# A change to a kernel

A Trainium2 kernel in raw Bass. Each change is traced through the code before it is run; then its result is given, and at the end why.

## The inputs

From the reference program:

~~~python
kernel_name = 'mk_sandwich_d1_jaxref_r4_2c6490'
~~~

The reference program's inputs, by name, type and shape:

~~~text
L0_attn_hidden_states: float32 [2, 2048, 512]
L0_attn_Wq: float32 [2048, 512]
L0_attn_bq: float32 [2048]
L0_attn_Wk: float32 [512, 512]
L0_attn_bk: float32 [512]
L0_attn_Wv: float32 [512, 512]
L0_attn_bv: float32 [512]
L0_attn_Wo: float32 [512, 2048]
L0_ffn_wg: float32 [32, 512]
L0_ffn_w1: float32 [32, 512, 192]
L0_ffn_v1: float32 [32, 512, 192]
L0_ffn_w2: float32 [32, 192, 512]
~~~

## The kernel

This version passes the check below. Parts that the changes do not touch are left out, as marked.

~~~python
import concourse.bass as bass
from concourse import mybir
from contextlib import ExitStack
BATCH, SEQ, HID = 2, 2048, 512
HEADS, KV_HEADS, HEAD_DIM = 16, 4, 128
EXPERTS, TOP_K, FFN = 32, 8, 192
P = 128
TOKENS = BATCH * SEQ
TILES = TOKENS // P
BATCH_TILES = SEQ // P
KC = HID // P
GROUP = HEADS // KV_HEADS
CHUNKS = HEADS // GROUP
# ... lines 14 to 29 stand in the diff
PIECES = [(k * UP, UP) for k in range(KC)] + [(W13, HID), (W13 + HID, HID)]
FRING = 8
XRING = 14
FOUT = 4
# ... lines 34 to 40 stand in the diff
    with ctx:
        def sb(name, shape, dt=f32):
            return ctx.enter_context(nc.sbuf_tensor(name, shape, dt))
        def sem(name):
            return ctx.enter_context(nc.semaphore(name))
        def wait(eng, s, v):
            if not (isinstance(v, int) and v <= 0):
                eng.wait_ge(s, v)
        def stand(eng):
            eng.sem_inc(s_stood, 1)
# ... lines 51 to 59 left out
        XH, XL, SH, SL = [t[:, :].rearrange("p (i k n) -> p i k n", i=2, k=KC) for t in (XHF, XLF, SHF, SLF)]
        RAW = sb("RAW", [P, RAW_N])
        raw2 = [RAW[:, 1024 * i:1024 * (i + 1)] for i in range(2)]
        XF = sb("X", [P, 2 * HID])
        X = XF[:, :].rearrange("p (i n) -> p i n", i=2)
        XN = sb("XN", [P, HID])
        LATE = sb("LATE", [P, RAW_N])
        XRES = LATE[:, 0:2 * HID].rearrange("p (i n) -> p i n", i=2)
        row = LATE[:, 2 * HID:4 * HID].rearrange("p (i n) -> p i n", i=2)
        ksum1 = LATE[:, 4 * HID:5 * HID]
        BIG = sb("BIG", [P, 4112])
# ... lines 71 to 79 left out
        on = BIG[:, 3584:4096]
        XR, SG, HX, TAIL = 0, 2 * ROW, 2 * ROW + 2 * FFN, ROW - W_COL
        WR = HX + 4 * P
# ... lines 83 to 89 stand in the diff
        kvs0 = sb("kvs0", [P, KV_HEADS * (HEAD_DIM + 1)])
        kvs1 = sb("kvs1", [P, KV_HEADS * (HEAD_DIM + 1)])
# ... lines 92 to 95 left out
        ident = sb("ident", [P, P])
# ... lines 97 to 100 left out
        iota_e = sb("iota_e", [P, EXPERTS])
        carry = sb("carry", [P, EXPERTS])
# ... lines 103 to 107 left out
        mhalf = sb("mhalf", [P, 1])
# ... lines 109 to 112 left out
        lg = sb("lg", [P, EXPERTS])
        mx8 = sb("mx8", [P, TOP_K])
# ... lines 115 to 140 stand in the diff
        fn = BIG[:, 0:4096].rearrange("p (r j n) -> p r j n", r=FOUT, j=2)
        n = FRING * 2
        fbs = XRES[:, 0, 0:6 * n].rearrange("p (r j n) -> p r j n", r=FRING, j=2)
# ... lines 144 to 150 stand in the diff
        pq, pst, po = bank[1:3], bank[3:5], bank[5:7]
        et, eu, eh, ed = bank[0:2], bank[2:4], bank[4:6], bank[6:8]
        ET, EU, EH, ED = 0, 2 * HID, 4 * HID, 6 * HID
        raws = [RAW, LATE]
        s_stood = sem("stood")
        s_const, s_consts2, s_bias, s_wg = sem("const"), sem("const_pool"), sem("bias_loaded"), sem("wg_loaded")
        s_zero, s_zeroed, s_tz = sem("zero_ready"), sem("sum_zeroed"), sem("spare_rows_zeroed")
        s_raw = [sem("raw_loaded0"), sem("raw_loaded1")]
        s_whi, s_wlo = sem("weights_high"), sem("weights_low")
# ... lines 160 to 174 left out
        s_rt, s_x2t, s_lgt, s_lg, s_mx, s_nmx, s_ix, s_ixf = (sem("x2_transposed"), sem("x2t"), sem("logits"), sem("lg"),
                                                              sem("mx8"), sem("negmax"), sem("ix8"), sem("ixf"))
        s_oh, s_msk, s_ex, s_rank, s_rk = sem("one_hot"), sem("mask"), sem("ex"), sem("rank_done"), sem("rank")
        s_wun, s_wsum, s_wrec, s_wd, s_pf, s_pos = (sem("w_raw"), sem("w_sum"), sem("w_rec"), sem("w_row"),
# ... lines 179 to 190 stand in the diff
        s_add = [sem("e_added0"), sem("e_added1")]
        s_fl, s_fx = [sem(f"f_loaded{r}") for r in range(FRING)], sem("f_x2_loaded")
# ... lines 193 to 209 left out
        def run_b(eng, body):
            for lo, hi in B_PLAN:
                if hi - lo > 7:
                    pairs_of(lo, hi, eng, lambda t, s, b=lo // BATCH_TILES: body(t, s, b))
                else:
                    for t in range(lo, hi):
                        body(t, t % 2, min(t // BATCH_TILES, 1))
        def live(t, lag=0):
            return not isinstance(t, int) or 0 <= t - lag < TILES
# ... lines 219 to 226 stand in the diff
                for q in range(WSETS):
                    one(r * WSETS + q, q)
            for e in range(EXPERTS - WSETS, EXPERTS):
                total = one(e, e % WSETS)
# ... lines 231 to 299 stand in the diff
            def load(f, r):
                sp.dma_start(fa[:, r, :, :], acc_dram[bass.ds(f * PAIR, PAIR), :].rearrange("(j p) n -> p j n", p=P)).then_inc(s_fl[r], 16)
# ... lines 302 to 314 left out
        def moe_pe(pe):
            pe.sem_inc(s_T, 2)
            pe.sem_inc(s_U, 1)
            pe.sem_inc(s_H, 1)
            pe.sem_inc(s_D, 1)
            pe.wait_ge(s_cmp, 1)
# ... lines 321 to 328 stand in the diff
                last.then_inc(s_T, 1)
# ... lines 330 to 345 left out
            def down(g, s, off):
# ... lines 347 to 352 left out
                nc.tensor.matmul(ed[s], SL[:, s, 1, :], w2x, start=False, stop=False)
# ... lines 354 to 370 stand in the diff
            total = 2 * pairs
            act_t(total - 1, 1)
            down(total - 2, 0, slot_at(total))
            down(total - 1, 1, slot_at(total + 1))
        def moe_act(act):
            act.sem_inc(s_y, 2)
            def weights_high(e, q, i, piece):
                if piece == 0:
                    act.wait_ge(s_ewr[i], (e - i) * 32 + 64)
                src, n = PIECES[piece]
                to = q * WSET + (src if src < W13 else W2H if src == W13 else W2X)
                nc.scalar.activation(WB[:, to:to + n], raws[i][:, src:src + n], ACT.Copy).then_inc(s_ehi, 1)
# ... lines 383 to 390 left out
            def act_high(g, parity):
                act.wait_ge(s_H, g + 3)
                act.wait_ge(s_D, g + 2)
                nc.scalar.activation(SHF[:, at(0, parity, HID, 2 * P)], PS[:, at(EH, parity, HID, 2 * P)], ACT.Copy).then_inc(s_hh, 1)
            def evacuate(g, parity):
# ... lines 396 to 402 stand in the diff
                    weights_high(e, e, e, piece)
# ... lines 404 to 423 stand in the diff
            evacuate(total - 1, 1)
            for p in range(FSTEPS // FRING):
                for r in range(FRING):
# ... lines 427 to 431 left out
                    for j in range(2):
                        last = nc.scalar.activation(fn[:, r % FOUT, j, :], fa[:, r, j, :], ACT.Identity, bias=fnm[:, r, j:j + 1],
                                                    scale=frs[:, r, j:j + 1])
                    last.then_inc(s_fn, 1)
# ... lines 436 to 494 stand in the diff
            done(nc.vector.memset(hx[:, 1, :], 0.0))
            settled()
# ... lines 497 to 501 left out
            def weights_low(e, q, i, piece):
                dve.wait_ge(s_ehi, len(PIECES) * e + piece + 1)
                w = WB[:, q * WSET:(q + 1) * WSET]
                src, n = PIECES[piece]
                if src < W13:
                    low, high, rows = w[:, W13 + src:W13 + src + n], w[:, src:src + n], slice(0, P)
                elif src == W13:
                    low, high, rows = w[:, W2L:W2L + n], w[:, W2H:W2H + n], slice(0, P)
                else:
                    low, high, rows = w[64:P, W2X:W2X + n], w[64:P, W2X:W2X + n], slice(64, P)
                last = nc.vector.tensor_tensor(low, raws[i][rows, src:src + n], high.bitcast(f32), ALU.subtract)
                if piece + 1 == len(PIECES):
                    last.then_inc(s_elo, 1)
# ... lines 515 to 545 left out
            dve.wait_ge(s_T, 3)
            nc.vector.tensor_copy(BIG[:, WR:WR + TAIL], BIG[:, XR + W_COL:XR + ROW]).then_inc(s_wr, 1)
# ... lines 548 to 567 stand in the diff
            add_index(total - 1, 1)
# ... lines 569 to 593 left out
            add(FSTEPS - 2)
            add(FSTEPS - 1)
# ... lines 596 to 602 stand in the diff
                    first = pool.value_load(at_tile[0:1, 1, bass.ds(g + 2, 1)], min_val=0, max_val=MAX_TILES)
                    even, whole = (first + 1) >> 1, first >> 1
# ... lines 605 to 624 left out
        def _(sp):
# ... lines 626 to 675 left out
            def b_body(t, s, b):
# ... lines 677 to 681 left out
                if live(t):
                    if not (isinstance(t, int) and t < 2):
# ... lines 684 to 689 stand in the diff
                b_body(t, t % 2, 0)
            pairs_of(4, 16, sp, lambda t, s: b_body(t, s, 0))
            load_wo(1)
# ... lines 693 to 699 stand in the diff
        def _(pe):
            def split_matmuls(ps, terms, start=True, stop=True, inc=None):
                for i, (w, m) in enumerate(terms):
                    last = nc.tensor.matmul(ps, w, m, start=start and i == 0, stop=stop and i == len(terms) - 1)
# ... lines 704 to 831 left out
        def _(act):
# ... lines 833 to 887 left out
            def b_body(t, s, b):
                fixed = isinstance(t, int)
                for c in range(CHUNKS):
# ... lines 891 to 913 left out
                    if c == 1 and live(t, 2):
                        act.wait_ge(s_2rs, t - 1)
                        nc.scalar.activation(row[:, s, :], XRES[:, s, :], ACT.Identity, bias=nmr[:, 2:3],
# ... lines 917 to 923 stand in the diff
                        nc.scalar.activation(srow[:, 1 - s, 0:HID], row[:, 1 - s, :], ACT.Copy).then_inc(s_srow, 1)
                    if c == 3 and live(t, 1):
# ... lines 926 to 941 left out
        def _(dve):
            nc.vector.memset(ones[:, :], 1.0)
            nc.vector.memset(zero, 0.0).then_inc(s_zero, 1)
# ... lines 945 to 950 stand in the diff
                nc.vector.bn_stats(bst[:, slot, :], src).then_inc(s_stats, 1)
# ... lines 952 to 1014 left out
            def norm_rec(j, i, b, c):
                dve.wait_ge(s_sq, j + 1)
                for h in range(GROUP):
                    cols = slice(h * P, (h + 1) * P)
                    nc.vector.tensor_tensor_reduce(prod[:, cols], e[:, i, cols], ksumb[b][:, c * P:(c + 1) * P], 1.0, ATTN_EPS,
                                                   ALU.mult, ALU.add, nrm[:, h:h + 1]).then_inc(s_red, 1)
                dve.wait_ge(s_red, GROUP * j + GROUP)
# ... lines 1022 to 1028 stand in the diff
                nc.vector.max(mx8[:, :], lg[:, :]).then_inc(s_mx, 1)
                dve.wait_ge(s_mx, t + 1)
# ... lines 1031 to 1037 left out
                nc.vector.tensor_tensor(oh[:, :, :], ixf[:, s, :].rearrange("p (k a) -> p k a", a=1).to_broadcast((P, TOP_K, EXPERTS)),
                                        iota_e[:, :].rearrange("p (a n) -> p a n", a=1).to_broadcast((P, TOP_K, EXPERTS)),
# ... lines 1040 to 1088 stand in the diff
                        dve.wait_ge(s_q, j + 1)
                        nc.vector.tensor_tensor(z[:, i, :], pq[i][:, :], bq[:, c * HID:(c + 1) * HID], ALU.add).then_inc(s_zq, 1)
# ... lines 1091 to 1109 left out
                    if c == 2 and (not fixed or t + 1 < TILES):
# ... lines 1111 to 1116 stand in the diff
                        place(t - 3, 1 - s)
# ... lines 1118 to 1120 left out
        def _(pool):
# ... lines 1122 to 1142 left out
            for s in range(2):
                nc.gpsimd.iota(aidx[:, s:s + 1], [[0, 1]], base=TRASH + s * P, channel_multiplier=1).then_inc(s_pad0, 1)
# ... lines 1145 to 1151 stand in the diff
                rstd(0, s_mv, s_ve, s_rs, u + 1, s_xn)
            pool.wait_ge(s_tz, 16 * (SPARE // P))
# ... lines 1154 to 1161 stand in the diff
                    pool.wait_ge(s_pos, t + 1)
# ... lines 1163 to 1169 stand in the diff
                for c in range(CHUNKS):
                    if c == 0 and live(t, 2):
                        pool.wait_ge(s_on, t - 1)
                        pool.wait_ge(s_xres[s], (t - 2 - s) * 8 + 16)
                        nc.gpsimd.tensor_tensor(XRES[:, s, :], XRES[:, s, :], on, ALU.add).then_inc(s_x2, 1)
                    if c == 0 and (not fixed or t + 1 < TILES):
# ... lines 1176 to 1193 stand in the diff
    import numpy as np
# ... lines 1195 to 1212 left out
    args = [nc.dram_tensor(k, v.shape, mybir.dt.from_np(v.dtype), kind="ExternalInput").ap() for k, v in arrays.items()]
    out = nc.dram_tensor("out", (TOKENS, HID), mybir.dt.float32, kind="ExternalOutput").ap()
    x, wkv, bq, bkv, wq, wo, wg, w13, w2 = args
# ... lines 1216 to 1218 left out
~~~

## The check

Each version is built for the chip and then run in the instruction-level simulator with its race detector on. The run must end, and the outputs must be finite and agree with the reference within bounds. A version can fail by a data race, a semaphore race, a deadlock, NaN or inf, wrong values, a read of memory that it has not written, or a refusal by the build. The simulator fills memory that was never written with NaN and refuses most reads of bytes that still belong to an earlier tile. The race detector takes semaphore waits and drains, with what follows from them, as order. Queue order serves between TensorE's matmuls and transposes, except in the row-tile case below; on another engine it does not order a compute instruction's write after an earlier compute instruction's read, whatever the distance. It also counts as data races, when nothing orders them, two engines on one PSUM bank and 32-partition quadrant, reads included; two matmuls from different row tiles of one tiling mode into one bank and quadrant; and two Pool instructions in which different Q7 cores both read or both write the same 16 partitions, the cores being counted from each operand's start partition. A wait on an engine's compute instruction covers its earlier compute instructions. Most reads of SBUF or PSUM bytes last written under another tensor's name are refused, padding included.

## Change 1, to the kernel above

~~~diff
--- before.py
+++ after.py
@@ -14,16 +14,17 @@
 ATTN_EPS, NORM_EPS = 1e-6, 1e-5
 W_COL, ID_COL, ROW = HID, HID + EXPERTS, HID + EXPERTS + 4
 PAIR = 2 * P
-SPARE = BATCH * P
-CAP = SEQ + 2 * P
+SPARE = 2 * P
+PAGE = 2 * P
 TRASH = TOKENS
 UP = 2 * FFN
 W13 = KC * UP
 W2H, W2L, W2X = 2 * W13, 2 * W13 + HID, 2 * W13 + 2 * HID
 WSET = 2 * W13 + 3 * HID
 WSETS = 4
-MAX_TILES = TOKENS * TOP_K // P + BATCH * EXPERTS + 2
-HALF_TILES = SEQ // P + 1
+PAGES = TOKENS * TOP_K // P + EXPERTS
+EXTRA = PAGES
+MAX_TILES = PAGES + 2
 RING = 4
 RAW_N = W13 + 2 * HID
 FSTEPS = TOKENS // PAIR
@@ -34,7 +35,8 @@
 def layer(nc, x_in, wkv_in, bq_in, bkv_in, wq_in, wo_in, wg_in, w13_in, w2_in, out):
     f32, f32r, i32, u32 = mybir.dt.float32, mybir.dt.float32r, mybir.dt.int32, mybir.dt.uint32
     ALU, ACT, AX = mybir.AluOpType, mybir.ActivationFunctionType, mybir.AxisListType
-    sorted_dram = [nc.dram_tensor(f"sorted_rows{b}", (EXPERTS * CAP, ROW), f32, kind="Internal").ap() for b in range(BATCH)]
+    sorted_dram = nc.dram_tensor("sorted_rows", ((PAGES + 1) * PAGE, ROW), f32, kind="Internal").ap()
+    pages_dram = nc.dram_tensor("page_list", (TILES, EXPERTS, 2), f32, kind="Internal").ap()
     acc_dram = nc.dram_tensor("moe_sum", (TOKENS + SPARE, HID), f32, kind="Internal").ap()
     x2_dram = nc.dram_tensor("after_attention", (TOKENS, HID), f32, kind="Internal").ap()
     ctx = ExitStack()
@@ -83,7 +85,9 @@
         xr = BIG[:, XR:SG].rearrange("p (i n) -> p i n", i=2)
         hx = BIG[:, HX:WR].rearrange("p (i n) -> p i n", i=2)
         PADROW = WR + RING * TAIL
-        padrow = BIG[:, PADROW:PADROW + BATCH * ROW].rearrange("p (b n) -> p b n", b=BATCH)
+        padrow = BIG[:, PADROW:PADROW + 2 * ROW].rearrange("p (b n) -> p b n", b=2)
+        COMPARE, COMPARES = PADROW + 2 * ROW, 3
+        same = [BIG[:, COMPARE + i * MAX_TILES:COMPARE + (i + 1) * MAX_TILES] for i in range(COMPARES)]
         yb = X
         bq = sb("bq", [P, HEADS * HEAD_DIM])
         srow = sb("srow", [P, 2, ROW])
@@ -115,26 +119,35 @@
         ix8 = sb("ix8", [P, TOP_K], u32)
         ixf = sb("ixf", [P, 2, TOP_K])
         negmax = sb("negmax", [P, 1])
-        ex = sb("ex", [P, EXPERTS])
+        ex = lg
         oh = sb("oh", [P, TOP_K, EXPERTS])
         msk = sb("msk", [P, EXPERTS])
-        wun = sb("wun", [P, EXPERTS])
+        wun = ex
         wsum = sb("wsum", [P, 1])
         wrec = sb("wrec", [P, 1])
         rank = sb("rank", [P, EXPERTS])
         posf = sb("posf", [P, TOP_K])
         pos = sb("pos", [P, 2, TOP_K], u32)
-        count = sb("count", [P, BATCH, EXPERTS])
         AT, ES = MAX_TILES + 2, 4 * EXPERTS
         tn = bq[:, 0:ES].rearrange("p (i n) -> p i n", i=4)
         step = bq[:, ES:ES + 2 * EXPERTS].rearrange("p (i n) -> p i n", i=2)
-        ti = bq[:, 2 * ES:2 * ES + 2 * EXPERTS].bitcast(i32).rearrange("p (i n) -> p i n", i=2)
-        table = bq[0:1, 3 * ES:3 * ES + 6 * EXPERTS].bitcast(i32).rearrange("p (i n) -> p i n", i=6)
-        pair_n = bq[0:1, 5 * ES:5 * ES + 1].bitcast(i32)
-        iota_g = bq[:, 12 * ES:12 * ES + MAX_TILES]
-        at_tile = bq[0:1, 6 * ES:6 * ES + 2 * AT].bitcast(i32).rearrange("p (i n) -> p i n", i=2)
-        col = sb("col", [P, 3])
-        odd = sb("odd", [P, 3])
+        table = bq[0:1, 2 * ES:2 * ES + 3 * EXPERTS].bitcast(i32).rearrange("p (i n) -> p i n", i=3)
+        pair_n = bq[0:1, 3 * ES:3 * ES + 1].bitcast(i32)
+        listed = bq[:, 3 * ES + 2:3 * ES + 2 + 2 * TILES // 4].rearrange("p (k j) -> p k j", j=2)
+        at_listed = bq[:, 3 * ES + 32:3 * ES + 32 + TILES // 4]
+        fours = bq[:, 3 * ES + 64:3 * ES + 64 + EXPERTS]
+        iota_g = bq[:, 4 * ES:4 * ES + MAX_TILES]
+        at_tile = bq[0:1, 7 * ES:7 * ES + 3 * AT].bitcast(i32).rearrange("p (i n) -> p i n", i=3)
+        ti = sb("ti", [P, 2], i32)
+        page0 = sb("page0", [P, EXPERTS])
+        used = sb("used", [P, EXPERTS])
+        need = sb("need", [P, EXPERTS])
+        page = sb("page", [P, 2, EXPERTS])
+        pages = sb("pages", [P, EXPERTS])
+        spot = msk
+        plist = sb("plist", [P, EXPERTS, 2])
+        col = sb("col", [P, 4])
+        odd = sb("odd", [P, 4])
         aidx = sb("aidx", [P, 2], i32)
         fa, fx = [WB[:, at:at + n * 2 * HID].bitcast(f32).rearrange("p (r j n) -> p r j n", r=n, j=2)
                   for at, n in ((0, FRING), (WSETS * WSET, XRING))]
@@ -144,7 +157,7 @@
         fmv = XRES[:, 0, 6 * n:8 * n].rearrange("p (r j n) -> p r j n", r=FRING, j=2)
         fve = XRES[:, 0, 8 * n:9 * n].rearrange("p (r j) -> p r j", r=FRING)
         frs = XRES[:, 0, 9 * n:10 * n].rearrange("p (r j) -> p r j", r=FRING)
-        fnm = sb("fnm", [P, FRING, 2])
+        fnm = XRES[:, 0, 10 * n:11 * n].rearrange("p (r j) -> p r j", r=FRING)
         PS = ctx.enter_context(nc.psum_tensor("bank", [P, 8 * HID], f32))
         bank = [PS[:, i * HID:(i + 1) * HID] for i in range(8)]
         pt, pk, pv, pkv, pr = bank[0], bank[1:3], bank[3:5], bank[5:7], bank[7]
@@ -179,12 +192,17 @@
                                                     sem("pos_prod"), sem("pos"))
         s_posf, s_id, s_srow = sem("posf"), sem("id_col"), sem("sorted_row")
         s_sc = [sem("rows_sent0"), sem("rows_sent1")]
-        s_tab, s_tabd, s_cnt0 = sem("table_steps"), sem("table_ready"), sem("first_half_counted")
+        s_tab, s_tabd = sem("table_steps"), sem("table_ready")
+        s_pinit, s_need, s_page, s_used, s_spot, s_pages, s_plist = (sem("pages_set_up"), sem("pages_needed"), sem("pages_given"),
+                                                                    sem("page_filled"), sem("row_spot"), sem("pages_counted"), sem("pages_noted"))
+        s_pst, s_pld = sem("page_list_stored"), sem("page_list_loaded")
+        s_pcmp, s_pmm, s_notep = sem("page_compare"), sem("page_sums"), sem("page_step")
         s_col, s_cmp, s_tmm, s_tiles = sem("expert_columns"), sem("tile_compare"), sem("tile_sums"), sem("tile_table_ready")
         s_ewr, s_ehi, s_elo = [sem("ew_loaded0"), sem("ew_loaded1")], sem("ew_high"), sem("ew_low")
         s_pad0 = sem("padding_ready")
-        s_fill = sem("pads_filled")
-        s_ld, s_wr, s_T, s_exh, s_exl = sem("rows_loaded"), sem("row_tails"), sem("e_transposed"), sem("e_high"), sem("e_low")
+        s_fill, s_fillx = [sem("pads_filled0"), sem("pads_filled1")], sem("spare_page_filled")
+        s_ld = [sem("rows_loaded0"), sem("rows_loaded1")]
+        s_wr, s_T, s_exh, s_exl = sem("row_tails"), sem("e_transposed"), sem("e_high"), sem("e_low")
         s_U, s_sg, s_h = sem("e_up"), sem("e_silu"), sem("e_act")
         s_H, s_hh, s_hl = sem("e_act_transposed"), sem("e_act_high"), sem("e_act_low")
         s_D, s_y, s_aid, s_yf = sem("e_down"), sem("e_out"), sem("add_index"), sem("out_free")
@@ -219,8 +237,8 @@
         def each_expert(eng, body):
             eng.wait_ge(s_tabd, 1)
             def one(e, q):
-                n = eng.value_load(table[0:1, 2, bass.ds(e, 1)], min_val=2, max_val=2 * HALF_TILES)
-                first = eng.value_load(table[0:1, 3, bass.ds(e, 1)], min_val=0, max_val=MAX_TILES)
+                n = eng.value_load(table[0:1, 0, bass.ds(e, 1)], min_val=1, max_val=TOKENS // P + 1)
+                first = eng.value_load(table[0:1, 1, bass.ds(e, 1)], min_val=0, max_val=MAX_TILES)
                 body(e, q, first, n)
                 return first + n
             with eng.Fori(0, EXPERTS // WSETS - 1) as r:
@@ -231,69 +249,70 @@
             return total
         def at(base, parity, size, n):
             return bass.ds(parity * size + base, n)
+        def load_weights(eng, e, i):
+            to = raws[i]
+            eng.dma_start(to[:, 0:W13], w13_in[bass.ds(e, 1), :, :].rearrange("a p n -> p (a n)")).then_inc(s_ewr[i], 16)
+            eng.dma_start(to[:, W13:W13 + HID], w2_in[bass.ds(e, 1), 0:P, :].rearrange("a p n -> p (a n)")).then_inc(s_ewr[i], 16)
+            for h in range(2):
+                eng.dma_start(to[h * 64:(h + 1) * 64, W13 + HID:RAW_N],
+                              w2_in[bass.ds(e, 1), P:FFN, :].rearrange("a p n -> p (a n)")).then_inc(s_ewr[i], 16)
         def moe_sp(sp):
-            def load_weights(e, i):
-                to = raws[i]
-                sp.dma_start(to[:, 0:W13], w13_in[bass.ds(e, 1), :, :].rearrange("a p n -> p (a n)")).then_inc(s_ewr[i], 16)
-                sp.dma_start(to[:, W13:W13 + HID], w2_in[bass.ds(e, 1), 0:P, :].rearrange("a p n -> p (a n)")).then_inc(s_ewr[i], 16)
-                for h in range(2):
-                    sp.dma_start(to[h * 64:(h + 1) * 64, W13 + HID:RAW_N],
-                                 w2_in[bass.ds(e, 1), P:FFN, :].rearrange("a p n -> p (a n)")).then_inc(s_ewr[i], 16)
-            def fill_pads(e):
-                for b in range(BATCH):
-                    cnt = sp.value_load(table[0:1, 4 + b, bass.ds(e, 1)], min_val=0, max_val=SEQ)
-                    sp.dma_start(sorted_dram[b][bass.ds(e * CAP + cnt, P), :], padrow[:, b, :]).then_inc(s_fill, 16)
-                if isinstance(e, int) and e == EXPERTS - 1:
-                    sp.dma_start(sorted_dram[1][bass.ds(e * CAP + cnt + P, P), :], padrow[:, 0, :]).then_inc(s_fill, 16)
-            def load_rows(g, src):
+            def fill_pads(e, i):
+                row = sp.value_load(table[0:1, 2, bass.ds(e, 1)], min_val=0, max_val=PAGES * PAGE)
+                sp.dma_start(sorted_dram[bass.ds(row, P), :], padrow[:, 0, :]).then_inc(s_fill[i], 16)
+            def load_rows(g, s):
+                row = sp.value_load(at_tile[0:1, 2, bass.ds(g + 2, 1)], min_val=0, max_val=PAGES * PAGE)
                 sp.wait_ge(s_T, g + 1)
                 sp.wait_ge(s_wr, g + 1)
-                sp.wait_ge(s_ld, 16 * g + 16)
                 stand(sp)
-                parity = g & 1
-                sp.dma_start(BIG[:, at(XR, parity, ROW, ROW)], src).then_inc(s_ld, 16)
+                sp.dma_start(xr[:, s, :], sorted_dram[bass.ds(row, P), :]).then_inc(s_ld[s], 16)
             def load_x2(f, r):
                 sp.dma_start(fx[:, bass.ds(r, 1), :, :].rearrange("p a j n -> p (a j) n"),
                              x2_dram[bass.ds(f * PAIR, PAIR), :].rearrange("(j p) n -> p j n", p=P)).then_inc(s_fx, 16)
             sp.wait_ge(s_m, BATCH * HEADS)
-            load_weights(0, 0)
+            load_weights(sp, 0, 0)
             for i in range(2):
                 sp.wait_ge(s_x2st[i], 16 * (TILES // 2))
             sp.wait_ge(s_rt, TILES)
             sp.wait_ge(s_srow, TILES)
             sp.wait_ge(s_rec, 4 * TILES)
-            load_weights(1, 1)
+            load_weights(sp, 1, 1)
             sp.wait_ge(s_elo, 1)
-            load_weights(2, 0)
+            load_weights(sp, 2, 0)
+            sp.wait_ge(s_pad0, 5)
+            sp.dma_start(sorted_dram[EXTRA * PAGE:EXTRA * PAGE + P, :], padrow[:, 1, :]).then_inc(s_fillx, 16)
+            sp.wait_ge(s_pst, 16 * TILES)
+            for q in range(4):
+                sp.dma_start(listed[q * EXPERTS:(q + 1) * EXPERTS, :, :],
+                             pages_dram.rearrange("(k q) e j -> q e k j", q=4)[q]).then_inc(s_pld, 16)
             sp.wait_ge(s_tabd, 1)
-            sp.wait_ge(s_pad0, 5)
-            fill_pads(0)
+            fill_pads(0, 0)
+            fill_pads(1, 1)
             for i in range(2):
                 sp.wait_ge(s_sc[i], TILES // 2 * TOP_K * 16)
-            sp.dma_start(BIG[:, XR + ROW:XR + ROW + HID], x_in[0:P, :]).then_inc(s_ld, 16)
-            def body(e, i, left):
-                n = [sp.value_load(table[0:1, b, bass.ds(e, 1)], min_val=1, max_val=HALF_TILES) for b in range(BATCH)]
-                first = sp.value_load(table[0:1, 3, bass.ds(e, 1)], min_val=0, max_val=MAX_TILES)
-                sp.wait_ge(s_fill, 32 * e + (32 if left > 1 else 48))
-                stand(sp)
-                if left > 1:
-                    fill_pads(e + 1)
-                for b in range(BATCH):
-                    with sp.Fori(0, n[b]) as t:
-                        load_rows((first + n[0] + t) if b else (first + t), sorted_dram[b][bass.ds(e * CAP + t * P, P), :])
-                if left > 3:
-                    sp.wait_ge(s_elo, e + 2)
-                    stand(sp)
-                    load_weights(e + 3, 1 - i)
-                return first + n[0] + n[1]
-            with sp.Fori(0, XRING) as r:
-                body(2 * r, 0, EXPERTS)
-                load_x2(r, r)
-                body(2 * r + 1, 1, EXPERTS)
-            for e in range(2 * XRING, EXPERTS):
-                total = body(e, e % 2, EXPERTS - e)
-            load_rows(total, sorted_dram[0][0:P, :])
-            pairs = sp.value_load(pair_n[0:1, 0:1], min_val=EXPERTS, max_val=MAX_TILES // 2)
+            sp.wait_ge(s_fillx, 16)
+            sp.wait_ge(s_tiles, 1)
+            def pair(p, fill=False):
+                for s in range(2):
+                    g = 2 * p + s
+                    if fill:
+                        sp.wait_ge(s_fill[s], 16 * p + 16)
+                        stand(sp)
+                    load_rows(g, s)
+                    if fill:
+                        fill_pads(g + 2, s)
+            with sp.Fori(0, XRING) as p:
+                pair(p, True)
+                load_x2(p, p)
+            for p in range(XRING, EXPERTS // 2 - 1):
+                pair(p, True)
+            for s in range(2):
+                sp.wait_ge(s_fill[s], 16 * (EXPERTS // 2))
+            total = sp.value_load(pair_n[0:1, 0:1], min_val=TOKENS * TOP_K // P // 2, max_val=PAGES // 2)
+            with sp.Fori(EXPERTS // 2 - 1, total) as p:
+                pair(p)
+            load_rows(2 * total, 0)
+            pairs = sp.value_load(pair_n[0:1, 0:1], min_val=TOKENS * TOP_K // P // 2, max_val=PAGES // 2)
             for i in range(2):
                 sp.wait_ge(s_add[i], 16 * pairs + 16)
                 stand(sp)
@@ -321,8 +340,14 @@
             for i in range(2):
                 last = nc.tensor.matmul(bank[6 + i][0:1, 0:MAX_TILES], col[:, i:i + 1], iota_g[:, :], start=True, stop=True)
             last.then_inc(s_tmm, 1)
-            def rows_t(g, s):
-                pe.wait_ge(s_ld, 16 * g + 32)
+            steps = TILES // 4
+            pe.wait_ge(s_pld, 64)
+            for k in range(steps + 1):
+                pe.wait_ge(s_pcmp, k + 1)
+                pages_of = listed[:, k, 1:2] if k < steps else col[:, 3:4]
+                nc.tensor.matmul(bank[5][0:1, 0:MAX_TILES], pages_of, same[k % COMPARES], start=k == 0, stop=k == steps).then_inc(s_pmm, 1)
+            def rows_t(g, s, p):
+                pe.wait_ge(s_ld[s], 16 * p + 16)
                 pe.wait_ge(s_exl, g)
                 for k in range(KC):
                     last = nc.tensor.transpose(et[s][:, k * P:(k + 1) * P], xr[:, s, k * P:(k + 1) * P], ident[:, :])
@@ -354,17 +379,17 @@
                 nc.tensor.matmul(ed[s], SH[:, s, 1, :], w2x, start=False, stop=True).then_inc(s_D, 1)
             def slot_at(i):
                 return pe.value_load(at_tile[0:1, 0, bass.ds(i, 1)], min_val=0, max_val=(WSETS - 1) * WSET)
-            pe.wait_ge(s_ld, 32)
+            pe.wait_ge(s_ld[0], 16)
             for k in range(KC):
                 last = nc.tensor.transpose(et[0][:, k * P:(k + 1) * P], xr[:, 0, k * P:(k + 1) * P], ident[:, :])
             last.then_inc(s_T, 1)
             pe.wait_ge(s_tiles, 1)
-            pairs = pe.value_load(pair_n[0:1, 0:1], min_val=EXPERTS, max_val=MAX_TILES // 2)
+            pairs = pe.value_load(pair_n[0:1, 0:1], min_val=TOKENS * TOP_K // P // 2, max_val=PAGES // 2)
             with pe.Fori(0, pairs) as p:
                 for s in range(2):
                     g = 2 * p + s
                     before, now = slot_at(g), slot_at(g + 2)
-                    rows_t(g + 1, 1 - s)
+                    rows_t(g + 1, 1 - s, p + s)
                     up(g, s, now)
                     act_t(g - 1, 1 - s)
                     down(g - 2, s, before)
@@ -396,7 +421,8 @@
                 act.wait_ge(s_D, g + 4)
                 act.wait_ge(s_yf, g + 3)
                 nc.scalar.activation(XF[:, at(0, parity, HID, HID)], PS[:, at(ED, parity, HID, HID)], ACT.Copy).then_inc(s_y, 1)
-            nc.scalar.activation(fnm[:, 0, 0:1], mhalf[:, :], ACT.Silu)
+            act.wait_ge(s_ex, TILES)
+            nc.scalar.activation(negmax[:, :], mhalf[:, :], ACT.Silu)
             act.wait_ge(s_q, 4 * TILES)
             for e in range(2):
                 for piece in range(len(PIECES)):
@@ -404,20 +430,22 @@
             act.wait_ge(s_T, 3)
             nc.scalar.activation(XHF[:, 0:HID], PS[:, ET:ET + HID], ACT.Copy).then_inc(s_exh, 1)
             def body(e, q, first, n):
-                more = not (isinstance(e, int) and e + 2 >= EXPERTS)
-                def tile(g, split):
+                def tile(g):
                     same = g & 1
                     other = (g + 1) & 1
                     rows_high(g + 1, other)
                     silu(g, same)
                     act_high(g - 1, other)
                     evacuate(g - 2, same)
-                    if split:
-                        for piece in range(len(PIECES)):
-                            weights_high(e + 2, (q + 2) % WSETS, q % 2, piece)
-                tile(first, more)
-                with act.Fori(1, n) as i:
-                    tile(first + i, False)
+                with act.Fori(0, n) as i:
+                    tile(first + i)
+                if not (isinstance(e, int) and e + 3 >= EXPERTS):
+                    act.wait_ge(s_elo, e + 2)
+                    stand(act)
+                    load_weights(act, e + 3, (q + 1) % 2)
+                if not (isinstance(e, int) and e + 2 >= EXPERTS):
+                    for piece in range(len(PIECES)):
+                        weights_high(e + 2, (q + 2) % WSETS, q % 2, piece)
             total = each_expert(act, body)
             act_high(total - 1, 1)
             evacuate(total - 2, 0)
@@ -436,59 +464,71 @@
         def moe_dve(dve):
             dve.wait_ge(s_rk, 2 * TILES)
             dve.wait_ge(s_posf, TILES)
-            dve.wait_ge(s_cnt0, 2)
             tab = [0]
             def done(inst):
                 tab[0] += 1
                 inst.then_inc(s_tab, 1)
             def settled():
                 dve.wait_ge(s_tab, tab[0])
-            done(nc.vector.tensor_copy(count[:, 1, :], carry[:, :]))
-            settled()
-            done(nc.vector.tensor_scalar(ti[:, :, :], count[:, :, :], float(P - 1), None, ALU.add))
-            settled()
-            done(nc.vector.tensor_scalar(ti[:, :, :], ti[:, :, :], P.bit_length() - 1, None, ALU.arith_shift_right))
-            settled()
-            done(nc.vector.tensor_scalar(tn[:, 0:2, :], ti[:, :, :], 1.0, None, ALU.max))
+            dve.wait_ge(s_plist, 2 * TILES)
+            dve.wait_ge(s_pages, TILES)
+            dve.wait_ge(s_pf, TILES)
+            done(nc.vector.tensor_scalar(tn[:, 2, :], pages[:, :], 1.0, None, ALU.add))
             done(nc.vector.memset(step[:, 0, :], 0.0))
-            settled()
-            done(nc.vector.tensor_tensor(tn[:, 2, :], tn[:, 0, :], tn[:, 1, :], ALU.add))
+            done(nc.vector.tensor_reduce(fours, ident[:, :].rearrange("p (q n) -> p n q", q=4), AX.X, ALU.add))
+            done(nc.vector.tensor_tensor(rank[:, :], page0[:, :], used[:, :], ALU.add))
             settled()
             done(nc.vector.tensor_tensor_scan(tn[:, 3, :], tn[:, 2, :], step[:, 0, :], 0.0, ALU.add, ALU.add))
             settled()
-            done(nc.vector.tensor_copy(ti[:, 0, 0:1], tn[:, 3, EXPERTS - 1:EXPERTS]))
+            total = tn[:, 3, EXPERTS - 1:EXPERTS]
+            done(nc.vector.tensor_copy(ti[:, 0:1], total))
+            done(nc.vector.tensor_copy(odd[:, 3:4], total))
+            done(nc.vector.tensor_scalar(table[:, 2, :], rank[0:1, :], float(PAGE), None, ALU.mult))
             settled()
-            done(nc.vector.tensor_scalar(ti[:, 0, 1:2], ti[:, 0, 0:1], 1, None, ALU.arith_shift_right))
+            done(nc.vector.tensor_scalar(ti[:, 1:2], ti[:, 0:1], 1, None, ALU.arith_shift_right))
             settled()
-            done(nc.vector.tensor_copy(odd[:, 0:1], ti[:, 0, 1:2]))
+            done(nc.vector.tensor_copy(odd[:, 0:1], ti[:, 1:2]))
             settled()
-            done(nc.vector.scalar_tensor_tensor(odd[:, 1:2], odd[:, 0:1], -2.0, tn[:, 3, EXPERTS - 1:EXPERTS], ALU.mult, ALU.add))
-            settled()
-            done(nc.vector.tensor_tensor(tn[:, 3, :], tn[:, 3, :], tn[:, 2, :], ALU.subtract))
+            done(nc.vector.scalar_tensor_tensor(odd[:, 1:2], odd[:, 0:1], -2.0, total, ALU.mult, ALU.add))
             done(nc.vector.tensor_copy(step[:, 1, 1:EXPERTS], tn[:, 2, 0:EXPERTS - 1]))
             done(nc.vector.memset(step[:, 1, 0:1], 0.0))
             done(nc.vector.memset(step[:, 0, :], float(WSET)))
             settled()
+            done(nc.vector.tensor_tensor(tn[:, 3, :], tn[:, 3, :], tn[:, 2, :], ALU.subtract))
             done(nc.vector.memset(step[:, 0, :].rearrange("p (r q) -> p r q", q=WSETS)[:, :, 0:1], float((1 - WSETS) * WSET)))
-            for i in (1, 2):
-                done(nc.vector.tensor_tensor(tn[:, i, EXPERTS - 1:EXPERTS], tn[:, i, EXPERTS - 1:EXPERTS], odd[:, 1:2], ALU.add))
             done(nc.vector.tensor_tensor(odd[:, 2:3], odd[:, 0:1], odd[:, 1:2], ALU.add))
             settled()
             done(nc.vector.memset(step[:, 0, 0:1], 0.0))
-            nc.vector.tensor_copy(table[:, 0:4, :], tn[0:1, :, :])
-            nc.vector.tensor_copy(pair_n[:, :], odd[0:1, 2:3])
-            nc.vector.tensor_copy(table[:, 4:6, :], count[0:1, :, :]).then_inc(s_tabd, 1)
+            done(nc.vector.tensor_tensor(tn[:, 2, EXPERTS - 1:EXPERTS], tn[:, 2, EXPERTS - 1:EXPERTS], odd[:, 1:2], ALU.add))
             settled()
-            for i, src in ((0, step[:, 0, :]), (1, step[:, 1, :]), (2, tn[:, 3, :])):
-                done(nc.vector.tensor_tensor_reduce(oh[:, i, :], ident[:, 0:EXPERTS], src, 1.0, 0.0, ALU.mult, ALU.add, col[:, i:i + 1]))
+            nc.vector.tensor_copy(table[:, 0:2, :], tn[0:1, 2:4, :])
+            nc.vector.tensor_copy(pair_n[:, :], odd[0:1, 2:3]).then_inc(s_tabd, 1)
+            for i, (which, src) in enumerate(((ident[:, 0:EXPERTS], step[:, 0, :]), (ident[:, 0:EXPERTS], step[:, 1, :]), (fours, tn[:, 3, :]),
+                                              (ident[:, 0:EXPERTS], iota_e[:, :]))):
+                done(nc.vector.tensor_tensor_reduce(oh[:, i, :], which, src, 1.0, 0.0, ALU.mult, ALU.add, col[:, i:i + 1]))
             settled()
+            steps = TILES // 4
             dve.wait_ge(s_pad0, 5)
+            dve.wait_ge(s_pld, 64)
+            done(nc.vector.tensor_scalar(at_listed, listed[:, :, 0], col[:, 2:3], None, ALU.add))
+            settled()
+            for k in range(steps):
+                if k >= COMPARES:
+                    dve.wait_ge(s_pmm, k - COMPARES + 1)
+                nc.vector.tensor_scalar(same[k % COMPARES], iota_g[:, :], at_listed[:, k:k + 1], None, ALU.is_equal).then_inc(s_pcmp, 1)
+            done(nc.vector.tensor_copy(col[EXPERTS:EXPERTS + 1, 2:3], odd[EXPERTS:EXPERTS + 1, 3:4]))
+            done(nc.vector.memset(col[EXPERTS:EXPERTS + 1, 3:4], float(EXTRA)))
+            settled()
+            dve.wait_ge(s_pmm, steps - COMPARES + 1)
+            nc.vector.tensor_scalar(same[steps % COMPARES], iota_g[:, :], col[:, 2:3], None, ALU.is_equal).then_inc(s_pcmp, 1)
+            dve.wait_ge(s_pcmp, steps + 1)
             nc.vector.tensor_scalar(iota_g[:, :], iota_g[:, :], col[:, 2:3], None, ALU.is_ge).then_inc(s_cmp, 1)
             dve.wait_ge(s_tmm, 1)
-            nc.vector.memset(at_tile[:, 0, 0:2], 0)
+            nc.vector.memset(at_tile[:, :, 0:2], 0)
             for i in range(2):
-                last = nc.vector.tensor_copy(at_tile[:, i, 2:2 + MAX_TILES], bank[6 + i][0:1, 0:MAX_TILES])
-            last.then_inc(s_tiles, 1)
+                nc.vector.tensor_copy(at_tile[:, i, 2:2 + MAX_TILES], bank[6 + i][0:1, 0:MAX_TILES])
+            dve.wait_ge(s_pmm, steps + 1)
+            nc.vector.tensor_scalar(at_tile[:, 2, 2:2 + MAX_TILES], bank[5][0:1, 0:MAX_TILES], float(PAGE), None, ALU.mult).then_inc(s_tiles, 1)
             dve.wait_ge(s_o, 4 * TILES)
             nc.vector.memset(SH[:, 0, 0:2, :].bitcast(f32), 0.0)
             nc.vector.memset(SL[:, 0, 0:2, :].bitcast(f32), 0.0)
@@ -548,20 +588,18 @@
             dve.wait_ge(s_exh, 1)
             nc.vector.tensor_tensor(XLF[:, 0:HID], PS[:, ET:ET + HID], XHF[:, 0:HID].bitcast(f32), ALU.subtract).then_inc(s_exl, 1)
             def body(e, q, first, n):
-                more = not (isinstance(e, int) and e + 2 >= EXPERTS)
-                def tile(g, split):
+                def tile(g):
                     same = g & 1
                     other = (g + 1) & 1
                     rows_low(g + 1, other)
                     gate(g, same, e)
                     act_low(g - 1, other)
                     add_index(g - 2, same)
-                    if split:
-                        for piece in range(len(PIECES)):
-                            weights_low(e + 2, (q + 2) % WSETS, q % 2, piece)
-                tile(first, more)
-                with dve.Fori(1, n) as i:
-                    tile(first + i, False)
+                with dve.Fori(0, n) as i:
+                    tile(first + i)
+                if not (isinstance(e, int) and e + 2 >= EXPERTS):
+                    for piece in range(len(PIECES)):
+                        weights_low(e + 2, (q + 2) % WSETS, q % 2, piece)
             total = each_expert(dve, body)
             act_low(total - 1, 1)
             add_index(total - 2, 0)
@@ -596,7 +634,7 @@
         def moe_pool(pool, add_rows):
             pool.sem_inc(s_yf, 3)
             pool.wait_ge(s_tiles, 1)
-            pairs = pool.value_load(pair_n[0:1, 0:1], min_val=EXPERTS, max_val=MAX_TILES // 2)
+            pairs = pool.value_load(pair_n[0:1, 0:1], min_val=TOKENS * TOP_K // P // 2, max_val=PAGES // 2)
             with pool.Fori(0, pairs) as p:
                 for s in range(2):
                     g = 2 * p + s
@@ -684,6 +722,10 @@
                         sp.wait_ge(s_x2st[s], (t - s) * 8)
                         sp.wait_ge(s_row, t - 1)
                     sp.dma_start(XRES[:, s, :], x_in[bass.ds(t * P, P), :]).then_inc(s_xres[s], 16)
+                if live(t, 4):
+                    sp.wait_ge(s_plist, 2 * t - 6)
+                    stand(sp)
+                    sp.dma_start(pages_dram[bass.ds(t - 4, 1), :, :], plist[0:1, :, :]).then_inc(s_pst, 16)
             b_body(0, 0, 0)
             load_wo(0)
             for t in (1, 2, 3):
@@ -693,7 +735,7 @@
             b_body(16, 0, 1)
             b_body(17, 1, 1)
             pairs_of(18, 30, sp, lambda t, s: b_body(t, s, 1))
-            for t in range(30, 35):
+            for t in range(30, 36):
                 b_body(t, t % 2, 1)
             moe_sp(sp)
         @block.tensor
@@ -917,7 +959,7 @@
                                              scale=rs[:, 2:3]).then_inc(s_row, 1)
                     if c == 2 and live(t, 3):
                         act.wait_ge(s_nmx, t - 2)
-                        wait(act, s_wun, t - 3)
+                        act.wait_ge(s_ix, t - 2)
                         nc.scalar.activation(ex[:, :], lg[:, :], ACT.Exp, bias=negmax[:, 0:1]).then_inc(s_ex, 1)
                     if c == 3 and live(t, 3):
                         wait(act, s_sc[1 - s], (t - 3 - (1 - s)) * 64)
@@ -945,6 +987,9 @@
             nc.vector.memset(vx[:, :, :, HEAD_DIM:HEAD_DIM + 2], 1.0)
             nc.vector.memset(srow[:, :, ID_COL:ROW], 0.0)
             nc.vector.memset(mhalf2[:, :], -0.5)
+            nc.vector.memset(used[:, :], -0.5)
+            nc.vector.memset(page[:, :, :], float(EXPERTS - 1))
+            nc.vector.memset(pages[:, :], 0.0).then_inc(s_pinit, 1)
             nc.vector.memset(mhalf[:, :], -0.5).then_inc(s_const, 1)
             def mean_var(src, slot, s_stats, s_out, n, s_used):
                 wait(dve, s_used, n - 1)
@@ -1022,7 +1067,7 @@
                 nc.vector.reciprocal(rec[:, i, :], nrm[:, :]).then_inc(s_rec, 1)
             def route(t, s):
                 dve.wait_ge(s_lgt, t + 1)
-                wait(dve, s_ex, t)
+                wait(dve, s_wd, t)
                 nc.vector.tensor_copy(lg[:, :], pr[:, 0:EXPERTS]).then_inc(s_lg, 1)
                 dve.wait_ge(s_lg, t + 1)
                 stand(dve)
@@ -1040,49 +1085,63 @@
                                         ALU.is_equal).then_inc(s_oh, 1)
                 dve.wait_ge(s_oh, t + 1)
                 wait(dve, s_rank, t)
-                wait(dve, s_wun, t)
+                wait(dve, s_spot, 3 * t)
                 nc.vector.tensor_reduce(msk[:, :], oh[:, :, :].rearrange("p k n -> p n k"), AX.X, ALU.add).then_inc(s_msk, 1)
             def ranks(t):
                 dve.wait_ge(s_rank, t + 1)
-                wait(dve, s_rk, 2 * t)
-                nc.vector.tensor_tensor(rank[:, :], pr[:, 64:64 + EXPERTS], carry[:, :], ALU.add).then_inc(s_rk, 1)
-                dve.wait_ge(s_rk, 2 * t + 1)
-                nc.vector.tensor_tensor(carry[:, :], pr[:, 128:128 + EXPERTS], carry[:, :], ALU.add).then_inc(s_rk, 1)
+                wait(dve, s_pf, t)
+                wait(dve, s_used, t)
+                nc.vector.scalar_tensor_tensor(rank[:, :], pr[:, 64:64 + EXPERTS], 1.0 / PAGE, used[:, :], ALU.mult, ALU.add).then_inc(s_rk, 1)
+                wait(dve, s_need, t)
+                nc.vector.scalar_tensor_tensor(carry[:, :], pr[:, 128:128 + EXPERTS], 1.0 / PAGE, used[:, :], ALU.mult, ALU.add).then_inc(s_rk, 1)
             def place(t, s):
+                dve.wait_ge(s_need, t + 1)
+                wait(dve, s_page, t)
+                wait(dve, s_notep, t - 1)
+                nc.vector.tensor_tensor_scan(page[:, s, :], need[:, :], need[:, :], page[:, 1 - s, EXPERTS - 1:EXPERTS], ALU.add, ALU.max
+                                             ).then_inc(s_page, 1)
+                dve.wait_ge(s_rk, 2 * t + 2)
+                nc.vector.scalar_tensor_tensor(used[:, :], need[:, :], -0.5, carry[:, :], ALU.mult, ALU.add).then_inc(s_used, 1)
                 dve.wait_ge(s_ex, t + 1)
                 dve.wait_ge(s_msk, t + 1)
                 nc.vector.tensor_tensor(wun[:, :], ex[:, :], msk[:, :], ALU.mult).then_inc(s_wun, 1)
+                dve.wait_ge(s_page, t + 1)
                 dve.wait_ge(s_wun, t + 1)
+                nc.vector.scalar_tensor_tensor(spot[:, :], rank[:, :], 0.0, page[:, s, :], ALU.is_ge, ALU.mult).then_inc(s_spot, 1)
                 nc.vector.reduce_sum(wsum[:, :], wun[:, :], AX.X).then_inc(s_wsum, 1)
+                dve.wait_ge(s_spot, 3 * t + 1)
+                wait(dve, s_pages, t)
+                nc.vector.tensor_tensor(spot[:, :], spot[:, :], page0[:, :], ALU.max).then_inc(s_spot, 1)
                 dve.wait_ge(s_wsum, t + 1)
                 nc.vector.reciprocal(wrec[:, :], wsum[:, :]).then_inc(s_wrec, 1)
+                dve.wait_ge(s_spot, 3 * t + 2)
+                nc.vector.tensor_tensor(rank[:, :], spot[:, :], rank[:, :], ALU.add).then_inc(s_spot, 1)
+                dve.wait_ge(s_wrec, t + 1)
+                wait(dve, s_sc[s], (t - s) * 64)
+                nc.vector.tensor_scalar(srow[:, s, W_COL:W_COL + EXPERTS], wun[:, :], wrec[:, 0:1], None, ALU.mult).then_inc(s_wd, 1)
+                dve.wait_ge(s_spot, 3 * t + 3)
                 nc.vector.tensor_tensor(oh[:, :, :], oh[:, :, :],
                                         rank[:, :].rearrange("p (a n) -> p a n", a=1).to_broadcast((P, TOP_K, EXPERTS)),
                                         ALU.mult).then_inc(s_pf, 1)
-                dve.wait_ge(s_wrec, t + 1)
-                wait(dve, s_sc[s], (t - s) * 64)
-                nc.vector.tensor_scalar(srow[:, s, W_COL:W_COL + EXPERTS], wun[:, :], wrec[:, 0:1], None, ALU.mult).then_inc(s_wd, 1)
                 dve.wait_ge(s_pf, t + 1)
                 wait(dve, s_pos, t)
                 nc.vector.reduce_sum(posf[:, :], oh[:, :, :], AX.X).then_inc(s_posf, 1)
+            def last_pages(t):
+                dve.wait_ge(s_notep, t + 1)
+                dve.wait_ge(s_spot, 3 * t + 2)
+                nc.vector.scalar_tensor_tensor(page0[:, :], plist[:, :, 1], 0.5, page0[:, :], ALU.add, ALU.max).then_inc(s_pages, 1)
             def list_places(t, s):
                 wait(dve, s_id, 2 * t)
                 nc.vector.tensor_copy(srow[:, s, ID_COL:ID_COL + 1], idf[:, :]).then_inc(s_id, 1)
                 dve.wait_ge(s_id, 2 * t + 1)
                 nc.vector.tensor_scalar(idf[:, :], idf[:, :], float(P), None, ALU.add).then_inc(s_id, 1)
                 dve.wait_ge(s_posf, t + 1)
-                nc.vector.scalar_tensor_tensor(pos[:, s, :], ixf[:, s, :], float(CAP), posf[:, :], ALU.mult, ALU.add).then_inc(s_pos, 1)
+                nc.vector.tensor_scalar(pos[:, s, :], posf[:, :], float(PAGE), None, ALU.mult).then_inc(s_pos, 1)
             def b_body(t, s, b):
                 fixed = isinstance(t, int)
                 for c in range(CHUNKS):
                     j = 4 * t + c
                     i = c % 2
-                    if fixed and c == 3 and t == BATCH_TILES + 3:
-                        dve.wait_ge(s_rk, 2 * BATCH_TILES)
-                        nc.vector.tensor_copy(count[:, 0, :], carry[:, :]).then_inc(s_cnt0, 1)
-                        dve.wait_ge(s_cnt0, 1)
-                        nc.vector.memset(carry[:, :], 0.0).then_inc(s_cnt0, 1)
-                        dve.wait_ge(s_cnt0, 2)
                     if c == 3 and live(t, 3):
                         ranks(t - 3)
                     if live(t):
@@ -1111,6 +1170,8 @@
                         x_low(t + TILES + 1, 1 - s)
                     if c == 0 and live(t, 4):
                         list_places(t - 4, s)
+                    if c == 2 and live(t, 4):
+                        last_pages(t - 4)
                     if c == 1 and live(t, 3):
                         route(t - 3, 1 - s)
                     if c == 3 and live(t, 3):
@@ -1145,7 +1206,7 @@
             pool.wait_ge(s_const, 1)
             rstd(0, s_mv, s_ve, s_rs, 1, s_xn)
             nc.gpsimd.iota(iota_e[:, :], [[1, EXPERTS]], base=0, channel_multiplier=0, allow_small_or_imprecise_dtypes=True).then_inc(s_consts2, 1)
-            nc.gpsimd.iota(carry[:, :], [[0, EXPERTS]], base=0, channel_multiplier=0, allow_small_or_imprecise_dtypes=True).then_inc(s_consts2, 1)
+            nc.gpsimd.iota(page0[:, :], [[1, EXPERTS]], base=0, channel_multiplier=0, allow_small_or_imprecise_dtypes=True).then_inc(s_consts2, 1)
             nc.gpsimd.iota(idf[:, :], [[0, 1]], base=0, channel_multiplier=1, allow_small_or_imprecise_dtypes=True).then_inc(s_consts2, 1)
             rstd(0, s_mv, s_ve, s_rs, 2, s_xn)
             with pool.Fori(2, TILES + 1) as u:
@@ -1154,8 +1215,27 @@
             pool.wait_ge(s_pad0, 2)
             for s in range(2):
                 add_rows(s, zero)
+            pool.wait_ge(s_consts2, 7)
+            pool.wait_ge(s_pinit, 1)
+            nc.gpsimd.tensor_scalar(page0[:, :], page0[:, :], 0.5, None, ALU.add).then_inc(s_pinit, 1)
             pool.wait_ge(s_ksum, 2)
-            def send(t, s, b, k0, k1):
+            def pages_needed(t):
+                pool.wait_ge(s_rk, 2 * t + 2)
+                wait(pool, s_used, t)
+                wait(pool, s_plist, 2 * t)
+                wait(pool, s_notep, t)
+                stand(pool)
+                nc.gpsimd.tensor_scalar(need[:, :], carry[:, :], 0.0, None, ALU.is_gt).then_inc(s_need, 1)
+            def note_pages(t, s):
+                pool.wait_ge(s_page, t + 1)
+                wait(pool, s_pst, 16 * t)
+                wait(pool, s_pages, t)
+                nc.gpsimd.tensor_tensor(pages[:, :], pages[:, :], need[:, :], ALU.add).then_inc(s_plist, 1)
+                nc.gpsimd.tensor_tensor(plist[:, :, 1], page[:, s, :], need[:, :], ALU.mult).then_inc(s_notep, 1)
+                pool.wait_ge(s_plist, 2 * t + 1)
+                pool.wait_ge(s_notep, t + 1)
+                nc.gpsimd.tensor_tensor(plist[:, :, 0], pages[:, :], need[:, :], ALU.mult).then_inc(s_plist, 1)
+            def send(t, s, k0, k1):
                 if k0 == 0:
                     pool.wait_ge(s_srow, t + 1)
                     pool.wait_ge(s_wd, t + 1)
@@ -1163,7 +1243,7 @@
                     pool.wait_ge(s_id, 2 * t + 1)
                     stand(pool)
                 for k in range(k0, k1):
-                    nc.gpsimd.indirect_dma_start(sorted_dram[b][:, :], bass.IndirectOffsetOnAxis(pos[:, s, k:k + 1], 0), srow[:, s, :],
+                    nc.gpsimd.indirect_dma_start(sorted_dram[:, :], bass.IndirectOffsetOnAxis(pos[:, s, k:k + 1], 0), srow[:, s, :],
                                                  None).then_inc(s_sc[s], 16)
             def b_body(t, s, b):
                 fixed = isinstance(t, int)
@@ -1176,18 +1256,22 @@
                         rstd(0, s_mv, s_ve, s_rs, t + TILES + 2, s_xn)
                     if c == 0 and live(t, 2):
                         rstd(2, s_2mv, s_2ve, s_2rs, t - 1, s_row)
+                    if c == 0 and live(t, 4):
+                        note_pages(t - 4, s)
+                    if c == 3 and live(t, 3):
+                        pages_needed(t - 3)
                     if c == 3 and live(t, 1):
                         rstd(1, s_omv, s_ove, s_ors, t, s_on)
                     if c == 0 and fixed and t == TILES + 1:
                         pool.wait_ge(s_st, 4 * TILES)
-                        nc.gpsimd.memset(BIG[:, WR:PADROW + BATCH * ROW], 0.0).then_inc(s_pad0, 1)
+                        nc.gpsimd.memset(BIG[:, WR:PADROW + 2 * ROW], 0.0).then_inc(s_pad0, 1)
                         pool.wait_ge(s_pad0, 3)
-                        nc.gpsimd.iota(padrow[:, :, HID + EXPERTS:ROW], [[P, BATCH], [0, ROW - ID_COL]], base=TRASH, channel_multiplier=1,
+                        nc.gpsimd.iota(padrow[:, :, HID + EXPERTS:ROW], [[P, 2], [0, ROW - ID_COL]], base=TRASH, channel_multiplier=1,
                                        allow_small_or_imprecise_dtypes=True).then_inc(s_pad0, 1)
                         nc.gpsimd.iota(iota_g, [[1, MAX_TILES]], base=0, channel_multiplier=0,
                                        allow_small_or_imprecise_dtypes=True).then_inc(s_pad0, 1)
                     if c > 0 and live(t, 4):
-                        send(t - 4, s, (t - 4) // BATCH_TILES if fixed else b, 3 * c - 3, min(3 * c, TOP_K))
+                        send(t - 4, s, 3 * c - 3, min(3 * c, TOP_K))
             run_b(pool, b_body)
             moe_pool(pool, add_rows)
 def kernel(**inputs):
~~~

### Trace

1. The hunks, in order.
 - Constants: `PAGE` 256, `PAGES` 288, `EXTRA` 288, `MAX_TILES` 290. One `sorted_dram` of pages, and a new `pages_dram`.
 - BIG gains three compare buffers `same`.
 - SBUF names: `ex = lg`, `wun = ex`, `spot = msk`. New `page0, used, need, page, pages, plist, ti`. The `bq` sub-areas move; `col`/`odd` get 4 columns; `fnm` moves into XRES.
 - Semaphores: new page semaphores; `s_fill` and `s_ld` become pairs.
 - `each_expert` reads table rows 0 and 1. `moe_sp` loads by page number; weight loads e+3 move to ACT.
 - `moe_pe`: nine page matmuls into bank 5, `s_pmm`. `moe_act`/`moe_dve`: loops without a split first tile; DVE builds the page table with `s_pcmp`.
 - Phase B: SP stores `plist`; DVE `ranks/place/last_pages`; Pool `pages_needed/note_pages/send`.

2. Page arithmetic. Does a position land in its page? Initially `used` = -0.5 and `page0` = e + 0.5, so a row of count r has rank r/256 - 0.5 and spot + rank = e + r/256, for r < 128. At r = 128 rank is 0, `is_ge` selects the new page p, and `max` keeps it since p exceeds the old page0; position is p + rank. Then `used` = carry - 0.5 and `page0` = p + 0.5. An exactly full page has carry 0, need 0, and the next row opens a page. The scan starts from 31, so new pages are 32 and up; 256 + 32 = 288 bounds them, and page 288 is EXTRA. The numbers close.

3. BIG space: ROW = 548, so SG = 1096, HX = 1480, WR = 1992, PADROW = 2136, COMPARE = 3232, end 3232 + 870 = 4102, under 4112. In `bq`, `at_tile` ends at 896 + 876 = 1772 of 2048; `iota_g` covers 512 to 802; `listed`, `at_listed`, `fours` lie at 386–402, 416–424, 448–480. A bank row of 290 fp32 fits 512. No overlap.

4. Aliases. Does Exp overwrite `lg` before `max` and the index read have finished? `act.wait_ge(s_ix, t - 2)` covers both for tile t-3. The next write of `lg` has `wait(dve, s_wd, t)`, and `s_wd` comes from the last read of `wun`. `spot` over `msk`: the PE read is covered by `s_rank` in `ranks`, the `wun` read by `s_wun`, and the next `msk` write by `wait(dve, s_spot, 3 * t)`. Closed.

5. `used`, `carry`, `need`, `page`. `ranks(t)` waits `s_pf` t, `s_used` t, `s_need` t before the writes. Pool's `need` write for t waits `s_used` t, `s_plist` 2t, `s_notep` t. `page[:, s]` is rewritten after `s_notep` t-1, so tile t-2's note has read it. The first `page0` read on DVE follows `s_need` 1, whose Pool instruction comes after Pool's add of 0.5. These close.

6. `plist` store. Pool's `note_pages(t)` waits `s_pst` 16t; SP's store of tile t waits `s_plist` 2t + 2. One store is in flight at a time, so the Trainium skill's warning (DMA page) about two DMAs filling one semaphore's count does not bite. SP now runs to t = 35, storing tile 31; `s_pst` reaches 512 = 16 * TILES.

7. Table phase, SP side. SP waits `s_pst`, loads `listed` in four DMAs (`s_pld` 64), then waits `s_tabd`. DVE gives `s_tabd` before its `s_pld` wait, and SP's listed loads do not need `s_tabd`. No cycle there.

8. Table phase, DVE against PE. DVE's order after `s_pld` is:
 - `at_listed`;
 - for k in 0..7 (`steps` = 32 // 4 = 8, `COMPARES` = 3): `if k >= COMPARES: dve.wait_ge(s_pmm, k - COMPARES + 1)`, then a compare with `s_pcmp` +1;
 - the sentinel row in `col`, the wait `s_pmm` 6, the ninth compare;
 - and only then `nc.vector.tensor_scalar(iota_g ... ALU.is_ge).then_inc(s_cmp, 1)`.

 The position of `s_cmp` last is forced by `iota_g`, which the `is_ge` overwrites in place.

9. PE's order in `moe_pe`: four `sem_inc` lines (`s_T`, `s_U`, `s_H`, `s_D`), then `pe.wait_ge(s_cmp, 1)`, then the two matmuls into banks 6 and 7 with `s_tmm`, then `pe.wait_ge(s_pld, 64)`, then the page loop with `pe.wait_ge(s_pcmp, k + 1)` and `s_pmm` +1. The `s_cmp` wait is printed unchanged, and the new hunk places the page loop after the `s_tmm` increment.

10. Can both meet? Trip k = 0, 1, 2 on DVE: no wait, `s_pcmp` = 3. Trip k = 3: wait `s_pmm` >= 1. PE stands at `s_cmp` >= 1 with `s_pmm` = 0, since its first page matmul comes after that wait. `s_cmp` is raised by DVE after trip k = 7 and the ninth compare. So DVE waits for PE and PE waits for DVE.

11. Could another line release either? `s_pmm` is a new semaphore, and every use of it must be in the diff: its only increment is on the page matmuls. `s_cmp` is incremented once in the printed code, by the `is_ge`. The lines of `moe_pe` from its `def` to the wait are printed without a gap, so no earlier page loop exists. An increment of `s_cmp` from a left-out line would have broken the wait's meaning in the passing version, where it guards `iota_g` for the matmuls. The waits are engine-queue waits, so neither engine passes them: the Trainium skill's hang page names an unsatisfiable set of semaphore waits as a usual cause of a hang.

12. Remaining places, briefly. Page sums: partition q*32 + e holds tile 4k + q; `fours` gives each partition its expert's first tile; column 3 holds the first page e, and row 32 the EXTRA page at the total. The values would be right. `s_fill[s]` has one fill in flight per semaphore. ACT's weight load for e+3 waits `s_elo` e + 2, after DVE's last read of that raw buffer. None of these is reached before the stop.

13. Weighing. The cycle in step 10 holds on every schedule, as 8 steps exceed 3 buffers whatever the routing. Nothing found earlier in phase B is a race or a refusal. The forecast is that the run stops in the table phase with DVE at `s_pmm` 1 and PE at `s_cmp` 1, the other engines behind `s_tiles`.

Verdict before the run: it deadlocks (chance of passing: 3 in 100).

### Result

The version deadlocked.

~~~text
DeadlockException: Deadlock detected!
simulate(): machine quiescent with 25 timeline(s) still parked — deadlock:
  core 0 I-12782: parked on SemWait { wait: SyncWait { sync_type: semaphore, id: 207, ant_name: Some("tile_table_ready"), wait_mode: sem_ge_imm, wait_value: Some(1), wait_reg: None }, receive_overhead_ns: 8 }
  core 0 I-3902: parked on SemWait { wait: SyncWait { sync_type: semaphore, id: 205, ant_name: Some("tile_compare"), wait_mode: sem_ge_imm, wait_value: Some(1), wait_reg: None }, receive_overhead_ns: 29 }
  core 0 I-529: parked on SemWait { wait: SyncWait { sync_type: semaphore, id: 211, ant_name: Some("ew_low"), wait_mode: sem_ge_imm, wait_value: Some(1), wait_reg: None }, receive_overhead_ns: 0 }
  core 0 I-5895: parked on SemWait { wait: SyncWait { sync_type: semaphore, id: 219, ant_name: Some("e_transposed"), wait_mode: sem_ge_imm, wait_value: Some(3), wait_reg: None }, receive_overhead_ns: 8 }
  core 0 I-9668: parked on SemWait { wait: SyncWait { sync_type: semaphore, id: 200, ant_name: Some("page_list_loaded"), wait_mode: sem_ge_imm, wait_value: Some(64), wait_reg: None }, receive_overhead_ns: 7 }
[cut]
~~~

## Trying a fix

The message shows a cycle that step 7 missed, before the one of step 10. I-529 is parked on `ew_low` at 1: SP's `sp.wait_ge(s_elo, 1)`. I-9668 is parked on `page_list_loaded` at 64: DVE's `dve.wait_ge(s_pld, 64)`. SP reaches the four `listed` loads only after `s_elo`; DVE raises `s_elo` in `weights_low`, after its table phase. The change put the new loads behind that old wait. `tile_compare` at 1 is PE at `s_cmp`, and the rest follow. A repair can load the list before waiting for `s_elo`; `s_rec` at 4 * TILES likely covers the last reads of `bq`. Step 10's cycle comes next: the page matmuls have to precede PE's `s_cmp` wait, since `is_ge` overwrites `iota_g` and cannot move forward.

~~~diff
--- before.py
+++ after.py
@@ -278,6 +278,4 @@
             sp.wait_ge(s_rec, 4 * TILES)
             load_weights(sp, 1, 1)
-            sp.wait_ge(s_elo, 1)
-            load_weights(sp, 2, 0)
             sp.wait_ge(s_pad0, 5)
             sp.dma_start(sorted_dram[EXTRA * PAGE:EXTRA * PAGE + P, :], padrow[:, 1, :]).then_inc(s_fillx, 16)
@@ -286,4 +284,6 @@
                 sp.dma_start(listed[q * EXPERTS:(q + 1) * EXPERTS, :, :],
                              pages_dram.rearrange("(k q) e j -> q e k j", q=4)[q]).then_inc(s_pld, 16)
+            sp.wait_ge(s_elo, 1)
+            load_weights(sp, 2, 0)
             sp.wait_ge(s_tabd, 1)
             fill_pads(0, 0)
@@ -337,8 +337,4 @@
             pe.sem_inc(s_H, 1)
             pe.sem_inc(s_D, 1)
-            pe.wait_ge(s_cmp, 1)
-            for i in range(2):
-                last = nc.tensor.matmul(bank[6 + i][0:1, 0:MAX_TILES], col[:, i:i + 1], iota_g[:, :], start=True, stop=True)
-            last.then_inc(s_tmm, 1)
             steps = TILES // 4
             pe.wait_ge(s_pld, 64)
@@ -347,4 +343,8 @@
                 pages_of = listed[:, k, 1:2] if k < steps else col[:, 3:4]
                 nc.tensor.matmul(bank[5][0:1, 0:MAX_TILES], pages_of, same[k % COMPARES], start=k == 0, stop=k == steps).then_inc(s_pmm, 1)
+            pe.wait_ge(s_cmp, 1)
+            for i in range(2):
+                last = nc.tensor.matmul(bank[6 + i][0:1, 0:MAX_TILES], col[:, i:i + 1], iota_g[:, :], start=True, stop=True)
+            last.then_inc(s_tmm, 1)
             def rows_t(g, s, p):
                 pe.wait_ge(s_ld[s], 16 * p + 16)
~~~

SP now brings `s_pld` to 64 without needing `s_elo`. PE answers each `s_pcmp`, so DVE gets past trip 3, raises `s_cmp`, and PE then raises `s_tmm`. The weight load of expert 2 still follows `s_elo` 1. New risks are the earlier write of `listed` into `bq` and bank 5 being written before `s_cmp`; `s_rec` and `s_pcmp` should order both. The expert phase has not yet run, so a hidden fault there is the main doubt. Chance of passing: 74 in 100.

The patched version passed the check.

The run confirms that both cycles are gone; it tests neither hunk alone, and the patched version was not run on a chip. The patch cures the fault. It gives up issuing expert 2's load before the list loads; that load could also follow `fill_pads(1, 1)`. "the page matmuls have to precede" is too wide: before `s_cmp` DVE needs `s_pmm` 6, six of nine. The `bq` ordering was a guess at left-out lines, marked "likely".

## Why change 1 failed

Before the change, SP's `s_elo` wait was safe because DVE's table needed no SP load at that point, and PE's `s_cmp` wait was safe because DVE needed no matmul that stands behind that wait before raising `s_cmp`. The change adds a need in the other direction to each. The second cycle was not run by itself. The rule, that an engine does not pass its own wait, comes from the code and the message. A chip would hang too: the Trainium skill's hang page lists unsatisfiable semaphore waits.

The trace in hindsight. The outcome was reached by a wrong cause: steps 8 to 11 prove a real cycle, but DVE never reached it. Step 7 is false: "No cycle there." It leaves out SP's `s_elo` wait. Step 13 is false: "DVE at `s_pmm` 1". So is "the other engines behind `s_tiles`": SP and one more waiter stand at other semaphores. "PE at `s_cmp` 1" agrees with the message. The patched version reorders PE as well, so the cycle of steps 8 to 11 is gone there too. Step 12's "None of these is reached before the stop" is too wide: DVE makes `fours` and column 3 of `col` before its `s_pld` wait. The arithmetic of steps 2 and 3 recounts correctly, but step 3's "No overlap" is too wide: the compare buffers, columns 3232 to 4102 of `BIG`, cover `on`, which is `BIG[:, 3584:4096]`. Only the order of the uses keeps the two apart.

To carry over. When a change makes one engine wait for work of another engine, list every wait that stands before that work on the other engine and check that none needs, directly or through a third engine, an increment that the first engine makes only after its new wait.
